# A change to a kernel

A Trainium2 kernel in raw Bass. Each change is traced through the code before it is run; then its result is given, and at the end why.

## The inputs

From the reference program:

~~~python
kernel_name = 'mk_conv_seq_d2_conv_nhwc64_0f0246'
~~~

The reference program's inputs, by name, type and shape:

~~~text
x: float32 [8, 256, 256, 64]
L0_conv_qkv_w: float32 [192, 64]
L0_conv_qkv_b: float32 [192]
L0_conv_proj_w: float32 [64, 64]
L0_conv_proj_b: float32 [64]
L0_conv_logit_scale: float32 [4, 1, 1]
L0_conv_cpb_w1: float32 [512, 2]
L0_conv_cpb_b1: float32 [512]
L0_conv_cpb_w2: float32 [4, 512]
L0_conv_norm1_g: float32 [64]
L0_conv_norm1_b: float32 [64]
L0_conv_norm2_g: float32 [64]
L0_conv_norm2_b: float32 [64]
L0_conv_fc1_w: float32 [256, 64]
L0_conv_fc1_b: float32 [256]
L0_conv_fc2_w: float32 [64, 256]
L0_conv_fc2_b: float32 [64]
L1_conv_w_real: float32 [64, 128, 128]
L1_conv_w_imag: float32 [64, 128, 128]
~~~

## The kernel

This version passes the check below. Parts that the changes do not touch are left out, as marked.

~~~python
from collections import namedtuple
from contextlib import ExitStack
import numpy as np
import concourse.bass as bass
from concourse import mybir
F32 = mybir.dt.float32
ALU = mybir.AluOpType
ACT = mybir.ActivationFunctionType
AX = mybir.AxisListType
P = 128
C = 64
HEADS, HD = 4, 16
WIN = 4
N = WIN * WIN
HID = 256
ROWS = 16
QW = 32
GPS = 4
SLOTS = 8
LAG = 7
PEEL = 16
RELS = (2 * WIN - 1) ** 2
KERNEL = 25
MODES = 128
T = 256
LNUP = 2.0 ** 16
EXP_SET = "natural_log_exp_and_others"
GELU_SET = "gelu_and_others"
# ... lines 29 to 56 left out
    dft = np.concatenate([fr, fi, -fi, fr], axis=1)
    inverse = np.concatenate([cr, ci], axis=1)
    average = np.concatenate([ma.T[:P], ma.T[P:]], axis=1)
# ... lines 60 to 62 left out
def swin_then_fourier(nc, x, qkv_wt, qkv_b, v_b, proj_wt, proj_b, logit_scale, cpb_w1t, cpb_b1, cpb_w2t,
                      n1g, n1b, n2g, n2b, fc1_wt, fc1_b, fc2_wt, fc2_b, w_real, w_imag,
                      coords, pick, parity, mean, dft, inverse, average, out, y, mix):
    B, H, W, _ = x.shape
    NS = B * H // ROWS
    G = NS * GPS
    BL1, NCH = out.shape[0], C
    HALF = W // 2
    xr = x.rearrange("b h w c -> (b h) w c")
    yr = y.rearrange("b h c w -> (b h) c w")
    with ExitStack() as ctx:
        def sb(name, cols):
            return ctx.enter_context(nc.sbuf_tensor(name, [P, cols], F32))
        def sem(name):
            return ctx.enter_context(nc.semaphore(name))
        ps = ctx.enter_context(nc.psum_tensor("ps", [P, 8, 512], F32))
        arena = sb("arena", 2 * T * C)
        used = [0]
        def carve(cols):
            a = used[0]
            used[0] += cols
            assert used[0] <= 2 * T * C
            return arena[:, a:a + cols]
# ... lines 86 to 118 left out
        prob = [carve(512) for _ in range(2)]
        mx, sm, rs = (carve(4 * SLOTS) for _ in range(3))
        pT = carve(512).rearrange("p (s q h i) -> p s q h i", s=SLOTS, q=2, h=2)
        vexp = carve(1024).rearrange("p (s h e d) -> p s h e d", s=SLOTS, h=HEADS, e=2)
        oT = carve(512).rearrange("p (a s i) -> p a s i", a=2, i=N)
        sq1, l1, r1, dn1, x1T = (carve(512) for _ in range(5))
        sq2, l2, r2, dn2, yg = (carve(512) for _ in range(5))
        x1o = [carve(512) for _ in range(4)]
        hT = [carve(1024).rearrange("p (a n) -> p a n", a=2) for _ in range(2)]
        ystripe = [sb(f"ystripe{i}", ROWS * HALF)[:, :].rearrange("p (r q n) -> p r q n", r=ROWS, q=GPS)
                   for i in range(2)]
        NB = 4
        dftm, invm, avgm = sb("dftm", 1024), sb("invm", 512), sb("avgm", 512)
        wri = [sb(f"wri{i}", 2 * P) for i in range(2)]
        vri = [sb(f"vri{i}", 512) for i in range(2)]
        amat = [sb(f"amat{i}", 512) for i in range(NB)]
        xch = [sb(f"xch{i}", 512) for i in range(NB)]
        orow = arena[:, :].rearrange("p (k n c) -> p k n c", k=2, c=C)
        mmb = [ps[:, 4, :], ps[:, 5, :]]
        acc, tr = ps[:, 6, :], ps[:, 7, :]
        M = ps[:, 0:2, :]
        S = ps[:, 2, :]
        PV = ps[:, 3:5, 0:256]
        PA = ps[:, 3, :]
        D1, H2, TR = ps[:, 5, :], ps[:, 6, :], ps[:, 7, :]
        XT, V1, V2 = D1, TR, PA
        consts, made, set_up = sem("consts"), sem("made"), sem("set_up")
        made_id, wts = sem("made_id"), sem("wts")
        x_in, y_out = sem("x_in"), [sem("y_out0"), sem("y_out1")]
# ... lines 148 to 159 left out
            sem(n) for n in ("biased", "maxed", "prob_sum", "prob_rec", "pT_sb"))
        dn1_sb, x1_sb, dn2_sb = sem("dn1_sb"), sem("x1_sb"), sem("dn2_sb")
        xo_sb, v0_sb, v1_sb, scaled, kn_sb, qe_sb = (
            sem(n) for n in ("xo_sb", "v0_sb", "v1_sb", "scaled", "kn_sb", "qe_sb"))
        shifted, probs, x1o_sb, yg_sb, y_sb = (
            sem(n) for n in ("shifted", "probs", "x1o_sb", "yg_sb", "y_sb"))
        passed = sem("passed")
        w_in = [sem("w_in0"), sem("w_in1")]
        v_ps, v_sb, m_ps, m_sb = sem("v_ps"), sem("v_sb"), sem("m_ps"), sem("m_sb")
        m_out = [sem(f"m_out{i}") for i in range(NB)]
        ch_in = [sem(f"ch_in{i}") for i in range(NB)]
        o_ps, o_act, o_dve, rows_out = sem("o_ps"), sem("o_act"), sem("o_dve"), sem("rows_out")
        def there(g):
            return not isinstance(g.base, int) or 0 <= g.base + g.off < G
        def need(eng, s, g, per=1):
            if there(g):
                assert isinstance(g.base, int) or PEEL + g.off >= 0
                eng.wait_ge(s, g.base * per + (g.off + 1) * per)
        def after(eng, *users):
            for s, g in users:
                if there(g):
                    need(eng, s, g)
                    return
        def settled(eng):
            eng.sem_inc(passed, 1)
        def before(g, n=1):
            return Group(g.base, g.off - n)
        def ring(g, n):
            return (g.off + (g.base if isinstance(g.base, int) else 0)) % n
        def over_groups(eng, step, unroll):
            for i in range(PEEL):
                step(i, 0)
            with eng.Fori(PEEL, G, unroll) as s:
                for k in range(unroll):
                    step(s, k)
            for i in range(G, G + LAG):
                step(i, 0)
        def ago(s, k):
            return [Group(s, k - d) for d in range(LAG + 2)]
        consts_in = 16 * 41
        block = ctx.enter_context(nc.Block())
        @block.sync
        def _(sp):
            n = [0]
            def const(dst, src):
                n[0] += 1
                sp.dma_start(dst, src).then_inc(consts, 16)
            sp.wait_ge(set_up, 5)
            for a in range(2):
                const(wqkv[a * C:a * C + C, :], qkv_wt)
# ... lines 210 to 222 left out
            const(bqkv[:, 0:C], qkv_b[0, 0:C].partition_broadcast(P))
            const(bv[0:C, 0:1], v_b)
            const(picks[0:RELS], pick.rearrange("r (m q) -> r m q", m=N))
            const(cw1[0:2, :], cpb_w1t)
            const(cco[0:2, :], coords)
            const(cb1, cpb_b1)
            const(cw2, cpb_w2t.rearrange("(k p) h -> p k h", k=4))
            const(par, parity)
            const(ones, mean)
            const(dftm[:, :], dft)
            const(invm[:, :], inverse)
            const(avgm[:, :], average)
            assert 16 * n[0] == consts_in, n[0]
            def mix_loads(c2, j, first):
                if not first:
                    sp.wait_ge(v_ps, c2 * 2 + (j - 1))
                sp.dma_start(wri[j][:, 0:P], w_real[bass.ds(c2 * 2 + j, 1)].rearrange("a m k -> (a m) k")).then_inc(w_in[j], 16)
                sp.dma_start(wri[j][:, P:2 * P], w_imag[bass.ds(c2 * 2 + j, 1)].rearrange("a m k -> (a m) k")).then_inc(w_in[j], 16)
            def mix_store(c2, j):
                sp.wait_ge(m_sb, c2 * 2 + j + 1)
                sp.dma_start(mix[bass.ds(c2 * 2 + j, 1)].rearrange("a p n -> (a p) n"), amat[j][:, :]).then_inc(m_out[j], 16)
            mix_loads(0, 0, True)
            mix_loads(0, 1, True)
            with sp.Fori(1, NCH // 2) as c2:
                for j in range(2):
                    mix_loads(c2, j, False)
                for j in range(2):
                    mix_store(c2 - 1, j)
            for j in range(2):
                mix_store(NCH // 2 - 1, j)
            def load_x(s, q, g):
                need(sp, xT_ps, before(g))
                for a in range(2):
                    src = xr[bass.ds(s * ROWS, ROWS)][:, a * HALF + q * QW:a * HALF + q * QW + QW, :]
                    for p in range(4):
                        sp.dma_start(xin[:, p, a * C:a * C + C], src[:, p * 8:p * 8 + 8, :]).then_inc(x_in, 16)
            def store_y(s, h):
                need(sp, y_sb, h)
                for a in range(2):
                    sp.dma_start(
                        yr[bass.ds(s * ROWS, ROWS), :, a * HALF:(a + 1) * HALF].rearrange("r c n -> c r n"),
                        ystripe[ring(h, 8) // GPS][a * C:(a + 1) * C].rearrange("p r q n -> p r (q n)")).then_inc(y_out[ring(h, 8) // GPS], 16)
            for i in range(PEEL):
                load_x(i // GPS, i % GPS, Group(i, 0))
                if i % GPS == 0 and i >= 12:
                    store_y((i - 12) // GPS, Group(i - 12, GPS - 1))
            with sp.Fori(2, NS // 2) as d:
                for k in range(8):
                    load_x(d * 2 + k // GPS, k % GPS, Group(d * 8, k))
                    if k % GPS == 0:
                        store_y(d * 2 + (k // GPS - 3), Group(d * 8, k - 12 + GPS - 1))
            for i in range(G, G + 9, GPS):
                store_y((i - 12) // GPS, Group(i - 12, GPS - 1))
            for i in range(2):
                sp.wait_ge(y_out[i], 16 * NS)
            for j in range(2):
                sp.wait_ge(m_out[j], 16 * (NCH // 2))
            def channel_in(b, cq, j, before):
                if before is not None:
                    sp.wait_ge(o_ps, before)
                c = cq * NB + j
                sp.dma_start(amat[j][:, :], mix[bass.ds(c, 1)].rearrange("a p n -> (a p) n")).then_inc(ch_in[j], 16)
                sp.dma_start(xch[j][:, :].rearrange("p (k n) -> p k n", k=2),
                             y[b].rearrange("(k t) c n -> t k c n", k=2)[:, :, bass.ds(c, 1), :].rearrange("t k c n -> t k (c n)")).then_inc(ch_in[j], 16)
            for b in range(BL1):
                for j in range(NB):
                    channel_in(b, 0, j, b * NCH + j + 1 - NB if b else None)
                with sp.Fori(1, NCH // NB) as cq:
                    for j in range(NB):
                        channel_in(b, cq, j, cq * NB + (b * NCH + j + 1 - NB))
        @block.tensor
        def _(pe):
            mm = pe.matmul
            pe.wait_ge(consts, consts_in)
            for k in range(4):
                mm(acc[:, k * RELS:(k + 1) * RELS], cw1[0:2, k * P:(k + 1) * P], cco[0:2, :],
                   start=True, stop=True).then_inc(made, 1)
            pe.wait_ge(set_up, 6)
            for k in range(4):
                ins = mm(tr[0:RELS, 0:HEADS], hid[:, k, :], cw2[:, k, :], start=(k == 0), stop=(k == 3))
            ins.then_inc(made, 1)
            pe.wait_ge(set_up, 8)
            for m in range(N):
                ins = mm(acc[:, 0:N * HEADS].rearrange("p (m h) -> p m h", h=HEADS)[:, m, :], picks[0:RELS, m, :],
                         table[0:RELS, :], start=True, stop=True)
            ins.then_inc(made, 1)
            pe.wait_ge(wts, 8)
            mm(tr[:, 0:HEADS], wpb[0:C + 1, :], bv[0:C + 1, :], start=True, stop=True).then_inc(made, 1)
            pe.wait_ge(wts, 9)
            mm(tr[:, 0:HEADS], ones, b2, start=True, stop=True).then_inc(made, 1)
            def mix_step(c2, j, first):
                pe.wait_ge(w_in[j], c2 * 32 + 32)
                if not first:
                    pe.wait_ge(v_sb, c2 * 2 + (j - 1))
                mm(mmb[j], wri[j][:, 0:P], dftm[:, 0:512], start=True, stop=False)
                mm(mmb[j], wri[j][:, P:2 * P], dftm[:, 512:1024], start=False, stop=True).then_inc(v_ps, 1)
            def mix_step2(c2, j, first):
                pe.wait_ge(v_sb, c2 * 2 + j + 1)
                if not first:
                    pe.wait_ge(m_sb, c2 * 2 + (j - 1))
                for k in range(2):
                    for r in range(2):
                        ins = mm(ps[:, j, k * T:(k + 1) * T], vri[j][:, r * T + k * P:r * T + (k + 1) * P],
                                 invm[:, r * T:(r + 1) * T], start=(r == 0), stop=(r == 1))
                ins.then_inc(m_ps, 1)
            for j in range(2):
                mix_step(0, j, True)
            for j in range(2):
                mix_step2(0, j, True)
            with pe.Fori(1, NCH // 2) as c2:
                for j in range(2):
                    mix_step(c2, j, False)
                for j in range(2):
                    mix_step2(c2, j, False)
            pe.wait_ge(m_sb, NCH)
            pe.wait_ge(set_up, 15)
            pe.wait_ge(wts, 10)
            pe.wait_ge(made_id, 3)
            def step(s, k):
                i0, i1, i2, i3, i4, i5, i6, i7, i8 = ago(s, k)
                def turn_x(g):
                    if there(g):
                        need(pe, x_in, g, 16 * 8)
                        after(pe, (dn1_sb, i5), (xT_sb, before(g)))
                        for p in range(4):
                            ins = pe.transpose(XT[:, p * P:(p + 1) * P], xin[:, p, :], ident)
                        ins.then_inc(xT_ps, 1)
# ... lines 350 to 361 left out
                def scores(g, part):
                    if there(g):
                        if part == 0:
                            need(pe, qT_sb, g)
                            need(pe, kT_sb, g)
                            need(pe, biased, before(g))
                            settled(pe)
                        for sl in range(part * 4, part * 4 + 4):
                            for q in range(2):
                                for e in range(2):
                                    c0 = sl * 64 + q * 32
                                    for cg in range(4):
                                        r = slice(32 * cg, 32 * cg + 32)
                                        ins = mm(S[r, c0 + e:c0 + 32:2], qT[r, sl, q, e:64:2],
                                                 kT[r, sl, q, e:32:2], start=True, stop=True,
                                                 tile_position=(32 * cg, 32 * cg))
                        if part == 1:
                            ins.then_inc(S_ps, 1)
# ... lines 380 to 409 left out
                def variance1(g):
                    if there(g):
                        need(pe, sq1_sb, g)
                        need(pe, l1_sb, before(g))
                        mm(V1, ones, sq1, start=True, stop=True).then_inc(var1_ps, 1)
                def variance2(g):
                    if there(g):
                        need(pe, sq2_sb, g)
                        after(pe, (oT_sb, i4), (l2_sb, before(g)))
                        mm(V2, ones, sq2, start=True, stop=True).then_inc(var2_ps, 1)
                def first_layer(g, kk, done):
                    if there(g):
                        if kk == 0:
                            need(pe, x1_sb, g)
                            after(pe, (gelu1, i6), (qkvB_sb, i1), (qkvA_sb, i1), (gelu0, before(g)))
                        else:
                            after(pe, (qkvB_sb, i0), (qkvA_sb, i0), (gelu0, i5), (gelu1, before(g)))
                        for a in range(2):
                            ins = mm(M[:, a, :], w1[a * C:a * C + C, kk * P:(kk + 1) * P], x1T[a * C:a * C + C, :],
                                     start=True, stop=True, tile_position=(a * C, 0))
                        ins.then_inc(done, 1)
                def second_layer(g, kk, done):
                    if there(g):
# ... lines 433 to 437 left out
                        for a in range(2):
                            ins = mm(H2[a * C:a * C + C, :], w2[:, kk, :], hT[kk][:, a, :],
                                     start=(kk == 0), stop=(kk == 1), tile_position=(0, a * C))
                        ins.then_inc(done, 1)
                turn_x(i0)
                weighted(i4, 0, pvA_ps)
# ... lines 444 to 447 left out
                project(i4)
                project_qkv(i0, 0, qkvA_ps)
                variance2(i6)
                variance1(i4)
                project_qkv(i0, 1, qkvB_ps)
                scores(i2, 0)
                scores(i2, 1)
                first_layer(i5, 1, fc1b_ps)
            over_groups(pe, step, 1)
            def channel(b, cq, j, first):
                pe.wait_ge(ch_in[j], cq * 32 + (b * (NCH // NB) + 1) * 32)
                if not first:
                    pe.wait_ge(o_dve if j % 2 else o_act, cq * 2 + (b * (NCH // 2) + j // 2 - 1))
                for k in range(2):
                    for r in range(2):
                        ins = mm(ps[:, j, k * T:(k + 1) * T], amat[j][:, r * T + k * P:r * T + (k + 1) * P],
                                 xch[j][:, r * T:(r + 1) * T], start=(r == 0), stop=(r == 1))
                ins.then_inc(o_ps, 1)
            for b in range(BL1):
                for j in range(NB):
                    channel(b, 0, j, b == 0)
                with pe.Fori(1, NCH // NB) as cq:
                    for j in range(NB):
                        channel(b, cq, j, False)
        @block.scalar
        def _(act):
            f = act.activation
            act.wait_ge(consts, consts_in)
            act.wait_ge(set_up, 7)
            f(table[0:RELS, :], table[0:RELS, :], ACT.Sigmoid).then_inc(set_up, 1)
            act.wait_ge(set_up, 13)
            f(scale, scale, ACT.Exp).then_inc(set_up, 1)
            def mix_step(c2, j, first):
                act.wait_ge(v_ps, c2 * 2 + j + 1)
                if not first:
                    act.wait_ge(m_ps, c2 * 2 + (j - 1))
                f(vri[j][:, :], mmb[j], ACT.Copy).then_inc(v_sb, 1)
            for j in range(2):
                mix_step(0, j, True)
# ... lines 487 to 489 left out
            def step(s, k):
                i0, i1, i2, i3, i4, i5, i6, i7, i8 = ago(s, k)
                def keep_x(g):
                    if there(g):
                        need(act, xT_ps, g)
                        need(act, qkvB_ps, before(g))
                        need(act, xo_sb, before(g))
                        f(xT.rearrange("p s (n j e) -> p (s n) j e", j=WIN, e=2),
                          XT.rearrange("p (n e j) -> p n j e", e=2, j=WIN), ACT.Copy).then_inc(xT_sb, 1)
                def square(g):
                    if there(g):
                        need(act, qkvB_sb, g)
                        need(act, summed, before(g))
                        f(sq, qkv[ring(g, 4)][:, 0:2].rearrange("p w s n -> p (w s n)"), ACT.Square).then_inc(squared, 1)
                def log_norm(g):
                    if there(g):
                        need(act, clamped, g)
                        f(lss, ssc[ring(g, 2)], ACT.Ln, scale=LNUP).then_inc(logged, 1)
                def root_norm(g):
                    if there(g):
                        need(act, logged, g)
                        need(act, qe_sb, before(g, 2))
                        need(act, kn_sb, before(g, 2))
                        f(rn[ring(g, 2)].rearrange("p w s h -> p (w s h)"), lss, ACT.Exp, scale=-0.5, bias=up)\
                            .then_inc(rooted, 1)
                def exponent(g):
                    if there(g):
                        need(act, shifted, g)
                        f(prob[ring(g, 2)], prob[ring(g, 2)], ACT.Exp).then_inc(exped, 1)
                def keep_o(g):
                    if there(g):
                        need(act, pvB_ps, g)
                        need(act, proj_ps, before(g))
                        f(oT.rearrange("p a (s b j) i -> p b (a s) (j i)", b=2, j=2),
                          PV.rearrange("p b (s n) -> p b s n", n=32), ACT.Copy).then_inc(oT_sb, 1)
                def square1(g):
                    if there(g):
                        need(act, proj_ps, g)
                        need(act, var1_ps, before(g))
                        f(sq1, D1, ACT.Square, bias=be1).then_inc(sq1_sb, 1)
                def log1(g):
                    if there(g):
                        need(act, var1_ps, g)
                        f(l1, V1, ACT.Ln, bias=eps).then_inc(l1_sb, 1)
                def root1(g):
                    if there(g):
                        need(act, l1_sb, g)
                        need(act, dn1_sb, before(g))
                        f(r1, l1, ACT.Exp, scale=-0.5).then_inc(r1_sb, 1)
                def square2(g):
                    if there(g):
                        need(act, fc2b_ps, g)
                        need(act, var2_ps, before(g))
                        f(sq2, H2, ACT.Square, bias=be2).then_inc(sq2_sb, 1)
                def log2(g):
                    if there(g):
                        need(act, var2_ps, g)
                        f(l2, V2, ACT.Ln, bias=eps).then_inc(l2_sb, 1)
                def root2(g):
                    if there(g):
                        need(act, l2_sb, g)
                        need(act, dn2_sb, before(g))
                        f(r2, l2, ACT.Exp, scale=-0.5).then_inc(r2_sb, 1)
                def gelu(g, kk, ready, free, done):
                    if there(g):
                        need(act, ready, g)
                        need(act, free, before(g))
                        f(hT[kk], M, ACT.Gelu, bias=b1[:, kk:kk + 1]).then_inc(done, 1)
# ... lines 558 to 565 left out
                act.preload_act_table_set(GELU_SET)
                gelu(i6, 1, fc1b_ps, fc2b_ps, gelu1)
                keep_x(i0)
                square(i1)
                keep_o(i4)
                gelu(i5, 0, fc1a_ps, fc2a_ps, gelu0)
                square2(i6)
                square1(i4)
            over_groups(act, step, 4)
            def put(b, cq, j):
                act.wait_ge(o_ps, cq * NB + (b * NCH + j + 1))
                f(orow[:, :, :, bass.ds(cq * NB + j, 1)].rearrange("p k n c -> p (k n) c"),
                  ps[:, j, :].unsqueeze(2), ACT.Copy).then_inc(o_act, 1)
            for i in range(2):
                act.wait_ge(y_out[i], 16 * NS)
            for b in range(BL1):
                if b:
                    act.wait_ge(rows_out, 64 * b)
                with act.Fori(0, NCH // NB) as cq:
                    for j in (0, 2):
                        put(b, cq, j)
                act.wait_ge(o_dve, (b + 1) * NCH // 2)
                act.wait_ge(o_act, (b + 1) * NCH // 2)
                for k in range(2):
                    for hh in range(2):
                        act.dma_start(out[b, k * P:(k + 1) * P, hh * 128:(hh + 1) * 128, :].rearrange("t n c -> t (n c)"),
                                      orow[:, k, hh * 128:(hh + 1) * 128, :].rearrange("p n c -> p (n c)"))\
                            .then_inc(rows_out, 16)
            act.wait_ge(rows_out, 64 * BL1)
        @block.vector
        def _(dve):
            tt, ts, stt = dve.tensor_tensor, dve.tensor_scalar, dve.scalar_tensor_tensor
            dve.memset(bqkv, 0.0).then_inc(set_up, 1)
            dve.memset(eps, 1e-5).then_inc(set_up, 1)
            dve.memset(up, float(8.0 * np.log(2.0))).then_inc(set_up, 1)
            dve.memset(bv, 1.0).then_inc(set_up, 1)
            dve.memset(b2, 1.0).then_inc(set_up, 1)
            dve.wait_ge(consts, consts_in)
# ... lines 604 to 606 left out
            dve.wait_ge(wts, 3)
            ts(rsum[:, 4:5], rsum[:, 0:1], 1.0 / C, None, ALU.mult).then_inc(wts, 1)
            ts(rsum[0:C + 1, 5:6], rsum[0:C + 1, 1:2], 1.0 / C, None, ALU.mult).then_inc(wts, 1)
            ts(rsum[:, 6:8], rsum[:, 2:4], 1.0 / C, None, ALU.mult).then_inc(wts, 1)
            dve.wait_ge(wts, 6)
            ts(wpb[0:C + 1, :], wpb[0:C + 1, :], rsum[0:C + 1, 5:6], None, ALU.subtract).then_inc(wts, 1)
            for k in range(2):
                ins = ts(w2[:, k, :], w2[:, k, :], rsum[:, 6 + k:7 + k], None, ALU.subtract)
            ins.then_inc(wts, 1)
            for e in range(2):
                ins = ts(wpe[:, e, :], wp, rsum[:, 4:5], par[:, 2 + e:3 + e], ALU.subtract, ALU.mult)
            dve.wait_ge(made, 4)
            for k in range(4):
                ins = ts(hid[:, k, :], acc[:, k * RELS:(k + 1) * RELS], cb1[:, k:k + 1], 0.0, ALU.add, ALU.max)
            ins.then_inc(set_up, 1)
            dve.wait_ge(made, 5)
            dve.tensor_copy(table[0:RELS, :], tr[0:RELS, 0:HEADS]).then_inc(set_up, 1)
# ... lines 624 to 628 left out
            for e in range(2):
                tt(relb[:, :, :, e], relt[0], relt[1], ALU.add).then_inc(set_up, 1)
            ts(scale, scale, float(np.float32(np.log(100.0))), None, ALU.min).then_inc(set_up, 1)
            dve.wait_ge(made, 7)
            dve.tensor_copy(be1, tr[:, 0:1]).then_inc(wts, 1)
            dve.wait_ge(made, 8)
            ts(be2, b2[:, 0:1], tr[:, 0:1], None, ALU.subtract).then_inc(wts, 1)
            dve.wait_ge(set_up, 14)
            dve.tensor_copy(rsum[:, 0:1], eps).then_inc(set_up, 1)
            def mix_step(c2, j, first):
                dve.wait_ge(m_ps, c2 * 2 + j + 1)
                if not first:
                    dve.wait_ge(m_out[j], c2 * 16)
                tt(amat[j][:, :], ps[:, j, :], avgm[:, :], ALU.add).then_inc(m_sb, 1)
# ... lines 643 to 647 left out
            def step(s, k):
# ... lines 649 to 658 left out
                def sum_squares(g):
                    if there(g):
                        need(dve, squared, g)
                        dve.tensor_reduce(ss, sq.rearrange("p (n d) -> p n d", d=HD), AX.X, ALU.add).then_inc(summed, 1)
                def clamp(g):
                    if there(g):
                        need(dve, summed, g)
                        need(dve, logged, before(g, 2))
                        ts(ssc[ring(g, 2)], ss, 1e-24, None, ALU.max).then_inc(clamped, 1)
                def turn_k(g):
                    if there(g):
                        need(dve, kn_sb, g)
                        need(dve, S_ps, before(g))
                        dve.transpose(kT.rearrange("p s q n -> p (s q n)"), kn).then_inc(kT_sb, 1)
                def turn_q(g):
                    if there(g):
                        need(dve, qe_sb, g)
                        need(dve, S_ps, before(g))
                        dve.transpose(qT.rearrange("p s q n -> p (s q n)"), qe).then_inc(qT_sb, 1)
                def bias(g):
                    if there(g):
                        need(dve, S_ps, g)
                        tt(prob[ring(g, 2)].rearrange("p (s n) -> p s n", s=SLOTS), S.rearrange("p (s n) -> p s n", s=SLOTS),
                           relb.rearrange("p q m e -> p (q m e)").unsqueeze(1).to_broadcast([P, SLOTS, 64]),
                           ALU.add).then_inc(biased, 1)
                def maximum(g):
                    if there(g):
                        need(dve, biased, g)
                        need(dve, shifted, before(g))
                        dve.tensor_reduce(mx.rearrange("p (n e) -> p n e", e=2), prob[ring(g, 2)].rearrange("p (n m e) -> p n e m", m=N, e=2), AX.X, ALU.max)\
                            .then_inc(maxed, 1)
                def sum_prob(g):
                    if there(g):
                        need(dve, exped, g)
                        dve.tensor_reduce(sm.rearrange("p (n e) -> p n e", e=2), prob[ring(g, 2)].rearrange("p (n m e) -> p n e m", m=N, e=2), AX.X, ALU.add)\
                            .then_inc(prob_sum, 1)
                def invert(g):
                    if there(g):
                        need(dve, prob_sum, g)
                        need(dve, probs, before(g))
                        dve.reciprocal(rs, sm).then_inc(prob_rec, 1)
                def turn_prob(g):
                    if there(g):
                        need(dve, probs, g)
                        need(dve, pvB_ps, before(g))
                        dve.transpose(pT.rearrange("p s q h i -> p (s q h i)"), prob[ring(g, 2)]).then_inc(pT_sb, 1)
                def normed1(g):
                    if there(g):
                        need(dve, r1_sb, g)
                        stt(dn1, D1, be1, r1, ALU.add, ALU.mult).then_inc(dn1_sb, 1)
                def add1(g):
                    if there(g):
                        need(dve, dn1_sb, g)
                        need(dve, xo_sb, g)
                        need(dve, fc1b_ps, before(g))
                        need(dve, x1o_sb, before(g))
                        stt(x1T, dn1, g1, xTo[ring(g, 4)], ALU.mult, ALU.add).then_inc(x1_sb, 1)
                def normed2(g):
                    if there(g):
                        need(dve, r2_sb, g)
                        need(dve, yg_sb, before(g))
                        stt(dn2, H2, be2, r2, ALU.add, ALU.mult).then_inc(dn2_sb, 1)
                def gain2(g):
                    if there(g):
                        need(dve, dn2_sb, g)
                        need(dve, y_sb, before(g))
                        ts(yg, dn2, g2, None, ALU.mult).then_inc(yg_sb, 1)
                turn_q(i2)
                sum_squares(i1)
# ... lines 728 to 732 left out
                qkv_out(i0, 1, qkvB_ps, qkvB_sb)
                normed1(i4)
                turn_prob(i3)
                normed2(i6)
                add1(i4)
                bias(i2)
                maximum(i2)
                gain2(i6)
            over_groups(dve, step, 4)
            def put(b, cq, j):
                dve.wait_ge(o_ps, cq * NB + (b * NCH + j + 1))
                dve.tensor_copy(orow[:, :, :, bass.ds(cq * NB + j, 1)].rearrange("p k n c -> p (k n) c"),
                                ps[:, j, :].unsqueeze(2)).then_inc(o_dve, 1)
            for i in range(2):
                dve.wait_ge(y_out[i], 16 * NS)
            for b in range(BL1):
                if b:
                    dve.wait_ge(rows_out, 64 * b)
                with dve.Fori(0, NCH // NB) as cq:
                    for j in (1, 3):
                        put(b, cq, j)
        @block.gpsimd
        def _(pool):
            tt = pool.tensor_tensor
            pool.memset(ident, 0.0).then_inc(made_id, 1)
            pool.wait_ge(made_id, 1)
            pool.affine_select(out=ident, in_=ident, compare_op=ALU.not_equal, fill=1.0, base=0,
                               pattern=[[-1, P]], channel_multiplier=1).then_inc(made_id, 1)
            pool.memset(qe, 0.0).then_inc(made_id, 1)
            pool.wait_ge(made_id, 3)
            pool.wait_ge(consts, consts_in)
            pool.wait_ge(set_up, 15)
            def step(s, k):
                i0, i1, i2, i3, i4, i5, i6, i7, i8 = ago(s, k)
                def add_o1(g):
                    if there(g):
                        need(pool, xT_sb, g)
                        need(pool, x1_sb, before(g, 4))
                        tt(xTo[ring(g, 4)].rearrange("p (s e n) -> p s e n", s=4, e=2),
                           xT.rearrange("p s (n e) -> p s e n", e=2),
                           o1.unsqueeze(2).unsqueeze(3).to_broadcast([P, 4, 2, C]), ALU.add).then_inc(xo_sb, 1)
                def expand_v(g):
                    if there(g):
                        need(pool, qkvB_sb, g)
                        need(pool, pvB_ps, before(g))
                        for e, done in ((0, v0_sb), (1, v1_sb)):
                            tt(vexp.rearrange("p s h e d -> p (s h) e d")[:, :, e, :],
                               qkv[ring(g, 4)][:, 2].rearrange("p s (h d) -> p (s h) d", h=HEADS),
                               par[:, e:e + 1].unsqueeze(2).to_broadcast([P, 32, HD]), ALU.mult).then_inc(done, 1)
                def scale_norm(g):
                    if there(g):
                        need(pool, rooted, g)
                        r = rn[ring(g, 2)][:, 0]
                        tt(r, r, scale.unsqueeze(1).to_broadcast([P, SLOTS, HEADS]), ALU.mult).then_inc(scaled, 1)
                def norm_k(g):
                    if there(g):
# ... lines 789 to 802 left out
                def shift(g):
                    if there(g):
                        need(pool, maxed, g)
                        pr = prob[ring(g, 2)].rearrange("p (n m e) -> p n m e", m=N, e=2)
                        tt(pr, pr, mx.rearrange("p (n e) -> p n e", e=2).unsqueeze(2).to_broadcast([P, N, N, 2]), ALU.subtract).then_inc(shifted, 1)
                def divide(g):
                    if there(g):
                        need(pool, prob_rec, g)
                        pr = prob[ring(g, 2)].rearrange("p (n m e) -> p n m e", m=N, e=2)
                        tt(pr, pr, rs.rearrange("p (n e) -> p n e", e=2).unsqueeze(2).to_broadcast([P, N, N, 2]), ALU.mult).then_inc(probs, 1)
                def add_o2(g):
                    if there(g):
                        need(pool, x1_sb, g)
                        need(pool, y_sb, before(g, 4))
                        tt(x1o[ring(g, 4)], x1T, o2.to_broadcast([P, 512]), ALU.add).then_inc(x1o_sb, 1)
                def add2(g):
                    if there(g):
                        need(pool, yg_sb, g)
                        need(pool, x1o_sb, g)
                        r = ring(g, 8)
                        if r % GPS == 0:
                            if there(before(g, 8)):
                                pool.wait_ge(y_out[r // GPS], g.base * 4 + (g.off - r) * 4)
                        v = "p (n r j) -> p n r j"
                        tt(ystripe[r // GPS][:, :, r % GPS, :].rearrange("p r (n j) -> p n r j", j=WIN),
                           yg.rearrange(v, r=ROWS, j=WIN), x1o[ring(g, 4)].rearrange(v, r=ROWS, j=WIN),
                           ALU.add).then_inc(y_sb, 1)
                add_o2(i5)
                expand_v(i3)
                divide(i3)
                norm_k(i1)
                add_o1(i0)
                scale_norm(i1)
                norm_q(i1)
                add2(i6)
                shift(i2)
            over_groups(pool, step, 8)
def arrays_of(inputs):
    L0, L1 = "L0_conv_", "L1_conv_"
    t = lambda n: np.ascontiguousarray(np.asarray(inputs[L0 + n]).T)
    row = lambda n: np.asarray(inputs[L0 + n]).reshape(1, -1)
    cols = lambda n: np.ascontiguousarray(np.asarray(inputs[L0 + n]).reshape(-1, P).T)
    a = {"x": np.asarray(inputs["x"]), "qkv_wt": t("qkv_w"), "qkv_b": row("qkv_b"),
         "v_b": np.asarray(inputs[L0 + "qkv_b"])[2 * C:].reshape(-1, 1), "proj_wt": t("proj_w"),
         "proj_b": row("proj_b"), "logit_scale": np.asarray(inputs[L0 + "logit_scale"]).reshape(-1),
         "cpb_w1t": t("cpb_w1"), "cpb_b1": cols("cpb_b1"), "cpb_w2t": t("cpb_w2"),
         "n1g": row("norm1_g"), "n1b": row("norm1_b"), "n2g": row("norm2_g"), "n2b": row("norm2_b"),
         "fc1_wt": t("fc1_w"), "fc1_b": cols("fc1_b"), "fc2_wt": t("fc2_w"), "fc2_b": np.asarray(inputs[L0 + "fc2_b"]).reshape(-1, 1),
         "w_real": np.asarray(inputs[L1 + "w_real"]), "w_imag": np.asarray(inputs[L1 + "w_imag"])}
    a.update(shape_constants())
    return a
def kernel(**inputs):
    import concourse.bacc as _bacc
    from concourse.bass_utils import run_bass_kernel_spmd as _run
    nc = _bacc.Bacc("TRN2", target_bir_lowering=False, num_devices=1)
    arrays, args = {}, []
    for name, a in arrays_of(inputs).items():
        arrays[f"in_{name}"] = a
        args.append(nc.dram_tensor(f"in_{name}", a.shape, F32, kind="ExternalInput").ap())
    shape = tuple(inputs["x"].shape)
    args.append(nc.dram_tensor("out", shape, F32, kind="ExternalOutput").ap())
    b, h, w, c = shape
    args.append(nc.dram_tensor("y", (b, h, c, w), F32, kind="Internal").ap())
    args.append(nc.dram_tensor("mix", (C, P, 2 * T), F32, kind="Internal").ap())
    swin_then_fourier(nc, *args)
    r = _run(nc, [arrays], core_ids=[0])
    return r.results[0]["out"]
~~~

## The check

Each version is built for the chip and then run in the instruction-level simulator with its race detector on. The run must end, and the outputs must be finite and agree with the reference within bounds. A version can fail by a data race, a semaphore race, a deadlock, NaN or inf, wrong values, a read of memory that it has not written, or a refusal by the build. The simulator fills memory that was never written with NaN and refuses most reads of bytes that still belong to an earlier tile.

## Change 1, to the kernel above

~~~diff
--- before.py
+++ after.py
@@ -69,7 +69,8 @@
     BL1, NCH = out.shape[0], C
     HALF = W // 2
     xr = x.rearrange("b h w c -> (b h) w c")
-    yr = y.rearrange("b h c w -> (b h) c w")
+    BLOCKS, PHASES = C // 4, 4 * (out.shape[0] + 1) - 1
+    yr = y.rearrange("b h q c n -> (b h) q c n")
     with ExitStack() as ctx:
         def sb(name, cols):
             return ctx.enter_context(nc.sbuf_tensor(name, [P, cols], F32))
@@ -125,14 +126,23 @@
         sq2, l2, r2, dn2, yg = (carve(512) for _ in range(5))
         x1o = [carve(512) for _ in range(4)]
         hT = [carve(1024).rearrange("p (a n) -> p a n", a=2) for _ in range(2)]
-        ystripe = [sb(f"ystripe{i}", ROWS * HALF)[:, :].rearrange("p (r q n) -> p r q n", r=ROWS, q=GPS)
+        stripes = sb("stripes", 2 * ROWS * HALF)
+        ystripe = [stripes[:, i * ROWS * HALF:(i + 1) * ROWS * HALF].rearrange("p (r q n) -> p r q n", r=ROWS, q=GPS)
                    for i in range(2)]
-        NB = 4
-        dftm, invm, avgm = sb("dftm", 1024), sb("invm", 512), sb("avgm", 512)
-        wri = [sb(f"wri{i}", 2 * P) for i in range(2)]
-        vri = [sb(f"vri{i}", 512) for i in range(2)]
-        amat = [sb(f"amat{i}", 512) for i in range(NB)]
-        xch = [sb(f"xch{i}", 512) for i in range(NB)]
+        RING = 3
+        ring_mem = sb("ring_mem", RING * 4096)
+        amats = [ring_mem[:, i * 4096:i * 4096 + 2048].rearrange("p (c n) -> p c n", c=4) for i in range(RING)]
+        xchs = [ring_mem[:, i * 4096 + 2048:i * 4096 + 4096].rearrange("p (q r m) -> p q r m", q=4, r=2) for i in range(RING)]
+        cut = [0]
+        def piece(cols):
+            cut[0] += cols
+            return ring_mem[:, cut[0] - cols:cut[0]]
+        dftm, invm, avgm = piece(1024), piece(512), piece(512)
+        wri = [piece(2 * P) for i in range(2)]
+        vri = [piece(512) for i in range(2)]
+        amat = [piece(512) for i in range(2)]
+        stage = [stripes[:, i * ROWS * HALF:(i + 1) * ROWS * HALF].rearrange("p (c k n) -> p c k n", c=16, k=2)
+                 for i in range(2)]
         orow = arena[:, :].rearrange("p (k n c) -> p k n c", k=2, c=C)
         mmb = [ps[:, 4, :], ps[:, 5, :]]
         acc, tr = ps[:, 6, :], ps[:, 7, :]
@@ -166,9 +176,10 @@
         passed = sem("passed")
         w_in = [sem("w_in0"), sem("w_in1")]
         v_ps, v_sb, m_ps, m_sb = sem("v_ps"), sem("v_sb"), sem("m_ps"), sem("m_sb")
-        m_out = [sem(f"m_out{i}") for i in range(NB)]
-        ch_in = [sem(f"ch_in{i}") for i in range(NB)]
+        m_out = [sem(f"m_out{i}") for i in range(2)]
+        block_in = [sem(f"block_in{i}") for i in range(RING)]
         o_ps, o_act, o_dve, rows_out = sem("o_ps"), sem("o_act"), sem("o_dve"), sem("rows_out")
+        flushed = sem("flushed")
         def there(g):
             return not isinstance(g.base, int) or 0 <= g.base + g.off < G
         def need(eng, s, g, per=1):
@@ -197,6 +208,18 @@
         def ago(s, k):
             return [Group(s, k - d) for d in range(LAG + 2)]
         consts_in = 16 * 41
+        def active(p):
+            js = [j for j in range(4) if 0 <= p - j < 4 * BL1]
+            return js[0], js[-1] + 1
+        def staged(p):
+            return p % 4 if p >= 4 and p - p % 4 < 4 * BL1 else None
+        def loads(n):
+            lo, hi = active(n // 4)
+            return 1 + hi - lo
+        def block_count(n):
+            return 16 * sum(loads(m) for m in range(n % RING, n + 1, RING))
+        def flushes(p):
+            return sum(1 for m in range(p + 1) if staged(m) is not None)
         block = ctx.enter_context(nc.Block())
         @block.sync
         def _(sp):
@@ -229,9 +252,9 @@
             const(cw2, cpb_w2t.rearrange("(k p) h -> p k h", k=4))
             const(par, parity)
             const(ones, mean)
-            const(dftm[:, :], dft)
-            const(invm[:, :], inverse)
-            const(avgm[:, :], average)
+            const(dftm, dft)
+            const(invm, inverse)
+            const(avgm, average)
             assert 16 * n[0] == consts_in, n[0]
             def mix_loads(c2, j, first):
                 if not first:
@@ -240,7 +263,7 @@
                 sp.dma_start(wri[j][:, P:2 * P], w_imag[bass.ds(c2 * 2 + j, 1)].rearrange("a m k -> (a m) k")).then_inc(w_in[j], 16)
             def mix_store(c2, j):
                 sp.wait_ge(m_sb, c2 * 2 + j + 1)
-                sp.dma_start(mix[bass.ds(c2 * 2 + j, 1)].rearrange("a p n -> (a p) n"), amat[j][:, :]).then_inc(m_out[j], 16)
+                sp.dma_start(mix[bass.ds(c2, 1), :, j].rearrange("a p n -> (a p) n"), amat[j]).then_inc(m_out[j], 16)
             mix_loads(0, 0, True)
             mix_loads(0, 1, True)
             with sp.Fori(1, NCH // 2) as c2:
@@ -259,9 +282,11 @@
             def store_y(s, h):
                 need(sp, y_sb, h)
                 for a in range(2):
-                    sp.dma_start(
-                        yr[bass.ds(s * ROWS, ROWS), :, a * HALF:(a + 1) * HALF].rearrange("r c n -> c r n"),
-                        ystripe[ring(h, 8) // GPS][a * C:(a + 1) * C].rearrange("p r q n -> p r (q n)")).then_inc(y_out[ring(h, 8) // GPS], 16)
+                    for qq in range(2):
+                        sp.dma_start(
+                            yr[bass.ds(s * ROWS, ROWS), 2 * a + qq].rearrange("r c n -> c r n"),
+                            ystripe[ring(h, 8) // GPS][a * C:(a + 1) * C, :, 2 * qq:2 * qq + 2].rearrange("p r q n -> p r (q n)"))\
+                            .then_inc(y_out[ring(h, 8) // GPS], 16)
             for i in range(PEEL):
                 load_x(i // GPS, i % GPS, Group(i, 0))
                 if i % GPS == 0 and i >= 12:
@@ -273,23 +298,27 @@
                         store_y(d * 2 + (k // GPS - 3), Group(d * 8, k - 12 + GPS - 1))
             for i in range(G, G + 9, GPS):
                 store_y((i - 12) // GPS, Group(i - 12, GPS - 1))
-            for i in range(2):
-                sp.wait_ge(y_out[i], 16 * NS)
             for j in range(2):
                 sp.wait_ge(m_out[j], 16 * (NCH // 2))
-            def channel_in(b, cq, j, before):
-                if before is not None:
-                    sp.wait_ge(o_ps, before)
-                c = cq * NB + j
-                sp.dma_start(amat[j][:, :], mix[bass.ds(c, 1)].rearrange("a p n -> (a p) n")).then_inc(ch_in[j], 16)
-                sp.dma_start(xch[j][:, :].rearrange("p (k n) -> p k n", k=2),
-                             y[b].rearrange("(k t) c n -> t k c n", k=2)[:, :, bass.ds(c, 1), :].rearrange("t k c n -> t k (c n)")).then_inc(ch_in[j], 16)
-            for b in range(BL1):
-                for j in range(NB):
-                    channel_in(b, 0, j, b * NCH + j + 1 - NB if b else None)
-                with sp.Fori(1, NCH // NB) as cq:
-                    for j in range(NB):
-                        channel_in(b, cq, j, cq * NB + (b * NCH + j + 1 - NB))
+            def matrices_in(n):
+                sp.dma_start(amats[n % RING].rearrange("p (a c) n -> p a (c n)", a=2),
+                             mix[2 * (n % BLOCKS):2 * (n % BLOCKS) + 2].rearrange("a p c n -> p a (c n)")).then_inc(block_in[n % RING], 16)
+            def rows_in(n):
+                p, i = n // 4, n % 4
+                lo, hi = active(p)
+                for j in range(lo, hi):
+                    c = (p % 4) * 16 + i * 4
+                    src = y[(p - j) // 4, :, j, c:c + 4, :].rearrange("(r t) c n -> t r (c n)", r=2)
+                    sp.dma_start(xchs[n % RING][:, j], src).then_inc(block_in[n % RING], 16)
+            for n in range(RING):
+                matrices_in(n)
+            for i in range(2):
+                sp.wait_ge(y_out[i], 32 * NS)
+            for n in range(4 * PHASES):
+                if n >= RING:
+                    sp.wait_ge(o_ps, 4 * (n - RING) + 4)
+                    matrices_in(n)
+                rows_in(n)
         @block.tensor
         def _(pe):
             mm = pe.matmul
@@ -454,21 +483,21 @@
                 scores(i2, 1)
                 first_layer(i5, 1, fc1b_ps)
             over_groups(pe, step, 1)
-            def channel(b, cq, j, first):
-                pe.wait_ge(ch_in[j], cq * 32 + (b * (NCH // NB) + 1) * 32)
-                if not first:
-                    pe.wait_ge(o_dve if j % 2 else o_act, cq * 2 + (b * (NCH // 2) + j // 2 - 1))
+            def channel(x):
+                n, jc = x // 4, x % 4
+                lo, hi = active(n // 4)
+                if jc == 0:
+                    pe.wait_ge(block_in[n % RING], block_count(n))
+                if x >= 8:
+                    pe.wait_ge(o_dve if x % 2 else o_act, (x - 8) // 2 + 1)
                 for k in range(2):
                     for r in range(2):
-                        ins = mm(ps[:, j, k * T:(k + 1) * T], amat[j][:, r * T + k * P:r * T + (k + 1) * P],
-                                 xch[j][:, r * T:(r + 1) * T], start=(r == 0), stop=(r == 1))
+                        ins = mm(ps[:, x % 8, k * T + lo * 64:k * T + hi * 64],
+                                 amats[n % RING][:, jc, r * T + k * P:r * T + (k + 1) * P],
+                                 xchs[n % RING][:, lo:hi, r, jc * 64:jc * 64 + 64], start=(r == 0), stop=(r == 1))
                 ins.then_inc(o_ps, 1)
-            for b in range(BL1):
-                for j in range(NB):
-                    channel(b, 0, j, b == 0)
-                with pe.Fori(1, NCH // NB) as cq:
-                    for j in range(NB):
-                        channel(b, cq, j, False)
+            for x in range(16 * PHASES):
+                channel(x)
         @block.scalar
         def _(act):
             f = act.activation
@@ -572,26 +601,41 @@
                 square2(i6)
                 square1(i4)
             over_groups(act, step, 4)
-            def put(b, cq, j):
-                act.wait_ge(o_ps, cq * NB + (b * NCH + j + 1))
-                f(orow[:, :, :, bass.ds(cq * NB + j, 1)].rearrange("p k n c -> p (k n) c"),
-                  ps[:, j, :].unsqueeze(2), ACT.Copy).then_inc(o_act, 1)
+            def put(x):
+                p, c = x // 16, x % 64
+                lo, hi = active(p)
+                st = staged(p)
+                src = ps[:, x % 8, :].rearrange("p (k n) -> p k n", k=2)
+                act.wait_ge(o_ps, x + 1)
+                ins = None
+                runs = [(lo, hi)] if st is None else [(lo, st), (st + 1, hi)]
+                for a, b in runs:
+                    if a < b:
+                        ins = f(orow[:, :, a * 64:b * 64, c], src[:, :, a * 64:b * 64], ACT.Copy)
+                if st is not None:
+                    ins = f(stage[p % 2][:, x % 16], src[:, :, st * 64:st * 64 + 64], ACT.Copy)
+                ins.then_inc(o_act, 1)
+            def rows(p):
+                j = p % 4
+                b = (p - j) // 4 - 1
+                act.wait_ge(o_act, 8 * p)
+                act.wait_ge(o_dve, 8 * p)
+                for k in range(2):
+                    act.dma_start(out[b, k * P:(k + 1) * P, j * 64:(j + 1) * 64, :].rearrange("t n c -> t (n c)"),
+                                  orow[:, k, j * 64:(j + 1) * 64, :].rearrange("p n c -> p (n c)")).then_inc(rows_out, 16)
             for i in range(2):
-                act.wait_ge(y_out[i], 16 * NS)
-            for b in range(BL1):
-                if b:
-                    act.wait_ge(rows_out, 64 * b)
-                with act.Fori(0, NCH // NB) as cq:
-                    for j in (0, 2):
-                        put(b, cq, j)
-                act.wait_ge(o_dve, (b + 1) * NCH // 2)
-                act.wait_ge(o_act, (b + 1) * NCH // 2)
-                for k in range(2):
-                    for hh in range(2):
-                        act.dma_start(out[b, k * P:(k + 1) * P, hh * 128:(hh + 1) * 128, :].rearrange("t n c -> t (n c)"),
-                                      orow[:, k, hh * 128:(hh + 1) * 128, :].rearrange("p n c -> p (n c)"))\
-                            .then_inc(rows_out, 16)
-            act.wait_ge(rows_out, 64 * BL1)
+                act.wait_ge(y_out[i], 32 * NS)
+            for p in range(PHASES):
+                if p >= 4:
+                    rows(p)
+                if p >= 5:
+                    act.wait_ge(rows_out, 32 * (p - 4))
+                if staged(p - 2) is not None:
+                    act.wait_ge(flushed, flushes(p - 2))
+                for x in range(16 * p, 16 * p + 16, 2):
+                    put(x)
+            rows(PHASES)
+            act.wait_ge(rows_out, 32 * (PHASES - 3))
         @block.vector
         def _(dve):
             tt, ts, stt = dve.tensor_tensor, dve.tensor_scalar, dve.scalar_tensor_tensor
@@ -739,18 +783,29 @@
                 maximum(i2)
                 gain2(i6)
             over_groups(dve, step, 4)
-            def put(b, cq, j):
-                dve.wait_ge(o_ps, cq * NB + (b * NCH + j + 1))
-                dve.tensor_copy(orow[:, :, :, bass.ds(cq * NB + j, 1)].rearrange("p k n c -> p (k n) c"),
-                                ps[:, j, :].unsqueeze(2)).then_inc(o_dve, 1)
+            def put(x):
+                p, c = x // 16, x % 64
+                lo, hi = active(p)
+                st = staged(p)
+                src = ps[:, x % 8, :].rearrange("p (k n) -> p k n", k=2)
+                dve.wait_ge(o_ps, x + 1)
+                ins = None
+                runs = [(lo, hi)] if st is None else [(lo, st), (st + 1, hi)]
+                for a, b in runs:
+                    if a < b:
+                        ins = dve.tensor_copy(orow[:, :, a * 64:b * 64, c], src[:, :, a * 64:b * 64])
+                if st is not None:
+                    ins = dve.tensor_copy(stage[p % 2][:, x % 16], src[:, :, st * 64:st * 64 + 64])
+                ins.then_inc(o_dve, 1)
             for i in range(2):
-                dve.wait_ge(y_out[i], 16 * NS)
-            for b in range(BL1):
-                if b:
-                    dve.wait_ge(rows_out, 64 * b)
-                with dve.Fori(0, NCH // NB) as cq:
-                    for j in (1, 3):
-                        put(b, cq, j)
+                dve.wait_ge(y_out[i], 32 * NS)
+            for p in range(PHASES):
+                if p >= 5:
+                    dve.wait_ge(rows_out, 32 * (p - 4))
+                if staged(p - 2) is not None:
+                    dve.wait_ge(flushed, flushes(p - 2))
+                for x in range(16 * p + 1, 16 * p + 16, 2):
+                    put(x)
         @block.gpsimd
         def _(pool):
             tt = pool.tensor_tensor
@@ -822,7 +877,7 @@
                         r = ring(g, 8)
                         if r % GPS == 0:
                             if there(before(g, 8)):
-                                pool.wait_ge(y_out[r // GPS], g.base * 4 + (g.off - r) * 4)
+                                pool.wait_ge(y_out[r // GPS], g.base * 8 + (g.off - r) * 8)
                         v = "p (n r j) -> p n r j"
                         tt(ystripe[r // GPS][:, :, r % GPS, :].rearrange("p r (n j) -> p n r j", j=WIN),
                            yg.rearrange(v, r=ROWS, j=WIN), x1o[ring(g, 4)].rearrange(v, r=ROWS, j=WIN),
@@ -837,6 +892,16 @@
                 add2(i6)
                 shift(i2)
             over_groups(pool, step, 8)
+            def flush(p):
+                j, c = p % 4, p % 4 * 16
+                pool.wait_ge(o_act, 8 * p + 8)
+                pool.wait_ge(o_dve, 8 * p + 8)
+                pool.wait_ge(rows_out, 32 * (p - 3))
+                pool.tensor_copy(orow[:, :, j * 64:j * 64 + 64, c:c + 16],
+                                 stage[p % 2].rearrange("p c k n -> p k n c")).then_inc(flushed, 1)
+            for p in range(PHASES):
+                if staged(p) is not None:
+                    flush(p)
 def arrays_of(inputs):
     L0, L1 = "L0_conv_", "L1_conv_"
     t = lambda n: np.ascontiguousarray(np.asarray(inputs[L0 + n]).T)
@@ -862,8 +927,8 @@
     shape = tuple(inputs["x"].shape)
     args.append(nc.dram_tensor("out", shape, F32, kind="ExternalOutput").ap())
     b, h, w, c = shape
-    args.append(nc.dram_tensor("y", (b, h, c, w), F32, kind="Internal").ap())
-    args.append(nc.dram_tensor("mix", (C, P, 2 * T), F32, kind="Internal").ap())
+    args.append(nc.dram_tensor("y", (b, h, 4, c, w // 4), F32, kind="Internal").ap())
+    args.append(nc.dram_tensor("mix", (C // 2, P, 2, 2 * T), F32, kind="Internal").ap())
     swin_then_fourier(nc, *args)
     r = _run(nc, [arrays], core_ids=[0])
     return r.results[0]["out"]
~~~

### Trace

1. The diff, hunk by hunk.
 - `yr`, `BLOCKS`, `PHASES = 4*(BL1+1)-1`: y becomes (b, h, 4, c, 64).
 - SBUF: `stripes` holds both `ystripe` halves and also `stage`. `ring_mem` (3 slots of 4096 columns) holds `amats`/`xchs` and also `dftm, invm, avgm, wri, vri, amat`.
 - Semaphores: `m_out` shrinks to 2; `ch_in` becomes `block_in[3]`; `flushed` is new.
 - Helpers `active`, `staged`, `loads`, `block_count`, `flushes`.
 - sync: `mix_store` layout, four DMAs per stripe, `matrices_in`/`rows_in`.
 - tensor: `channel(x)` uses all eight PSUM banks.
 - scalar/vector: `put(x)`, `rows(p)`, `stage` writes, waits on `rows_out` and `flushed`.
 - gpsimd: the y_out factor goes from 4 to 8, and `flush(p)` is new.
 - DRAM shapes of y and mix.

2. Space. The arena is 2*256*64*4 = 128 KiB, `stripes` is 2*16*128*4 = 16 KiB and `ring_mem` is 48 KiB, which makes 192 KiB of about 208 KiB. Lines 86 to 118 are left out, so other allocations cannot be added. The pieces take 1024+512+512+512+1024+1024 = 4608 columns of 12288, so they cover slot 0 and the first 512 columns of slot 1.

3. Stripe stores. Each stripe now has 2*2 DMAs, +64 on one `y_out`. NS/2 stripes per semaphore give 32*NS, which is what the three final waits use. The pool wait `g.base * 8 + (g.off - r) * 8` is 64 per eight groups, which matches. The source `[:, :, 2*qq:2*qq+2]` merges two contiguous runs of 32 into 64, and the destination is [64, 16, 64]. Both sides agree.

4. Does `matrices_in(0)` overwrite `dftm` too early? It follows `sp.wait_ge(m_out[j], 16 * (NCH // 2))` for both j, 512 each. The last store waited for m_sb = 64, hence DVE's last add, hence m_ps, hence PE's last `invm` read, hence v_sb and the earlier `dftm` reads. The chain covers every piece.

5. Layouts. Pair c2, member j of mix is channel 2*c2+j; `amats` index a*2+c gives channel 4*(n%16)+2a+c. `rows_in` starts at (p%4)*16+i*4 = 4*(n%16). `put` uses x%64 with x = 4n+jc, which is the same channel. `xchs` reads y[b, :, j, c:c+4, :] as [128, 2, 256], equal to its destination. The matmul output is [128, (hi-lo)*64] and its moving operand [128, hi-lo, 64]: equal element counts, at most 256 columns. Whether the builder wants equal ranks is not shown.

6. Block ring. Phase 0 is active for j=0 only, so loads(0)=2 and PE waits block_in[0] >= 32, both DMAs. Block 3 reuses slot 0 after `o_ps >= 4`, which means block 0 is consumed, and PE had passed its wait before that. So the old wait on `block_in[0]` precedes every new increment. The last phase, 4*BL1+2, has active (3, 4). Can the first eight channels hit banks still read by the main loop? The first full `block_in[0]` needs `rows_in(0)`, which SP issues after both y_out totals, so the last group has left PSUM.

7. Bank reuse. x=8 waits o_act >= 1, put(0); x=9 waits o_dve >= 1, put(1); x=17 waits o_dve >= 5, put(9). Even banks belong to ScalarE and odd ones to VectorE, so no two engines share a bank. In `put` only the last instruction increments; the earlier copies precede it on a queue that the Trainium skill's PSUM page calls strict FIFO for ScalarE and VectorE.

8. Stage and flush. staged(p) is p%4 for 4 <= p < 4*BL1. In phase 4 column 0 goes to `stage[0]`, since `rows(4)` still reads column 0 of `orow`. flush(4) waits o_act and o_dve >= 40 and rows_out >= 32. `stage[0]` is rewritten in phase 6 after `flushed >= flushes(4)`. rows(8) reads column 0 after that same wait. The indices and counts work, provided each rows_out value means what it claims.

9. Does it? `rows(p)` issues two DMAs on the ScalarE queue, +16 each, on the single semaphore `rows_out`. The ScalarE loop:
`if p >= 4: rows(p)`
`if p >= 5: act.wait_ge(rows_out, 32 * (p - 4))`
 - p=4: rows(4) is issued, with no rows_out wait.
 - p=5: rows(5) is issued, and only then comes the wait for rows_out >= 32. Four DMAs may be in flight, able to bring 64 in total.
 The threshold 32 is meant to say that rows(4) has landed. It can also be reached by part of rows(4) and part of rows(5).

10. Is anything ordering rows(4) before rows(5) is issued? `rows(5)` waits `o_act >= 40` and `o_dve >= 40`, the end of phase 4's puts. In phase 4 neither ScalarE nor VectorE waits on rows_out (`p >= 5`). For BL1 > 1 the pool's flush(4) does wait for 32, but ScalarE learns of it only through `flushed` in phase 6 (`staged(p - 2)`). PE and SP never look at rows_out. So nothing orders them.

11. Does sharing one queue order the completions? The Trainium skill's DMA page states that completion is not FIFO per issuing engine, and that two in-flight DMAs sharing one semaphore let a wait pass before the earlier one has fully landed. So 32 is ambiguous. The removed code waited `rows_out, 64 * b` before issuing the next batch's DMAs, so each threshold was then a total of everything issued.

12. Who else depends on it? DVE in phase 5 waits rows_out >= 32 while rows(5) may already be incrementing, and pool's flush(4) waits for the same 32. Phase 6 repeats it: rows(6) is issued before the wait for 64 and only rows(4) might be known done. With BL1=1, PHASES=7, phases 5 and 6 still run and show it. The consequence in data: with BL1 > 1, phase 5 writes column 0 of `orow` directly, which rows(4) may still be reading. The final `32 * (PHASES - 3)` covers p=4..PHASES, which is PHASES-3 calls, an exact total and unambiguous.

13. Deadlock check. rows(p) needs puts through phase p-1, flush(p) needs rows(p) and the puts of phase p, and phase p+2 needs flush(p). Every edge points back, so no cycle shows.

14. Weighing. Addresses, counts, bank reuse and ring reuse close. The unequal matmul ranks and unseen allocations are small risks of a refusal. The fault that stands is `rows_out`: overlapping row stores on one counter with partial thresholds, present on every schedule because the issue precedes the wait in program order. The overwrite of `orow` under a DMA follows only from that. The forecast is a semaphore race at the rows_out waits around phase 5.

Verdict before the run: it fails with a semaphore race (chance of passing: 17 in 100).

### Result

The version failed with a semaphore race.

~~~text
SemaphoreRace: Activation (I-10828) increments semaphore 175:rows_out from 32 to 48 and is not ordered after DVE (I-12826)'s wait for it >= 32, which can be met by Activation (I-10800) (incremented it to 16), Activation (I-10801) (incremented it to 32) and also by Activation (I-10801) (incremented it to 32) and this update: on hardware the wait may pass after either.
~~~

## Trying a fix

Steps 9 to 12 found it: I-10800 and I-10801 are rows(4), I-10828 is the first store of rows(5), and I-12826 is VectorE's phase 5 wait for 32. Holding rows(p) behind ScalarE's existing wait serves the ScalarE, VectorE and pool waits together.

~~~diff
--- before.py
+++ after.py
@@ -627,8 +627,8 @@
                 act.wait_ge(y_out[i], 32 * NS)
             for p in range(PHASES):
+                if p >= 5:
+                    act.wait_ge(rows_out, 32 * (p - 4))
                 if p >= 4:
                     rows(p)
-                if p >= 5:
-                    act.wait_ge(rows_out, 32 * (p - 4))
                 if staged(p - 2) is not None:
                     act.wait_ge(flushed, flushes(p - 2))
~~~

The increments of rows(p) now come after all those up to 32 * (p - 4), which phase p waits for on VectorE and flush(p - 1) waits for on the pool. rows(PHASES) can still overlap rows(PHASES - 1), but only the final total counts either. The new wait needs only earlier stores, so it adds no cycle. The remaining risk is a hidden second fault in flush, the strided copies or a left-out line. Chance of passing: 86 in 100.

The patched version passed the check.

The run confirms that with the wait ahead of `rows(p)` the semaphore race is gone and no second fault shows in the check; the patched version was not run on a chip. The patch cures the fault. It gives up the overlap of one phase's two row stores with the next phase's, except between `rows(PHASES - 1)` and `rows(PHASES)`.

## Why change 1 failed

The rule is in the message and in the Trainium skill's DMA page, which states that DMAs in flight sharing a semaphore can fill a count early. The earlier kernel was protected by `64 * b`, waited before the next batch's DMAs. A chip could be harmed where BL1 > 1, since phase 5 writes column block 0 of `orow`, which `rows(4)` reads (not run).

The trace in hindsight. The forecast before the first run was right. Steps 9 to 12 decided it. False: step 7, "no two engines share a bank"; TensorE writes all eight banks, four of which ScalarE also reads and four VectorE, and `o_ps`, `o_act` and `o_dve` order them. The other counts recompute: 32*NS, 4608 columns, PHASES-3 calls. The patched version keeps the matmul with unequal ranks and the same SBUF sizes, so the doubts in steps 2, 5 and 14 are settled for the build. The `orow` overwrite of step 12 is absent from it, since the count then means that the earlier stores have landed. No verdict rested on left-out lines.

To carry over. When a change makes DMAs of successive phases share one semaphore with stepped thresholds, check each total that some engine waits for. The increments beyond it must be ordered after that wait, or after all the increments that it counts. A wait for the total on the issuing engine, before it starts the next DMAs, gives this order; a wait placed after them does not. A semaphore for each set of DMAs in flight avoids the question.
